# A change to a kernel

A Trainium2 kernel in raw Bass. Each change is traced through the code before it is run; then its result is given, and at the end why.

## The inputs

From the reference program:

~~~python
kernel_name = 'mk_adaln_ffn_d2_seqx_r8_5d5998'
~~~

The reference program's inputs, by name, type and shape:

~~~text
x: float32 [64, 32, 512]
itok_B_8_3872: int32 [64]
itok_B_2_6: int32 [64]
L0_cond_log_dt: float32 [32]
L0_cond_C: float32 [32, 64, 2]
L0_cond_log_A_real: float32 [32, 64]
L0_cond_A_imag: float32 [32, 64]
L0_cond_D: float32 [32]
L0_ffn_weight: float32 [512, 512]
L0_ffn_lora_A: float32 [8, 512, 16]
L0_ffn_lora_B: float32 [8, 16, 512]
L0_ffn_gw1: float32 [32, 512]
L0_ffn_gb1: float32 [32]
L0_ffn_ln_gamma: float32 [32]
L0_ffn_ln_beta: float32 [32]
L0_ffn_gw2: float32 [8, 32]
L0_ffn_gb2: float32 [8]
L1_cond_W_gate: float32 [1376, 512]
L1_cond_W_up: float32 [1376, 512]
L1_cond_W_down: float32 [512, 1376]
L1_cond_A_gate: float32 [1, 16, 16, 512]
L1_cond_B_gate: float32 [1, 16, 1376, 16]
L1_cond_A_up: float32 [1, 16, 16, 512]
L1_cond_B_up: float32 [1, 16, 1376, 16]
L1_cond_A_down: float32 [1, 16, 16, 1376]
L1_cond_B_down: float32 [1, 16, 512, 16]
L1_ffn_gate_w: float32 [16, 512]
L1_ffn_w_gate_up: float32 [16, 256, 512]
L1_ffn_w_down: float32 [16, 512, 128]
L1_ffn_shared_w_gate_up: float32 [1024, 512]
L1_ffn_shared_w_down: float32 [512, 512]
~~~

## The kernel

This version passes the check below. Parts that the changes do not touch are left out, as marked.

~~~python
import concourse.bass as bass
from concourse import mybir
from contextlib import ExitStack
F32 = mybir.dt.float32
F32R = mybir.dt.float32r
I32 = mybir.dt.int32
U32 = mybir.dt.uint32
ALU = mybir.AluOpType
ACT = mybir.ActivationFunctionType
AX_X = mybir.AxisListType.X
P = 128
B, H, D = 64, 32, 512
N = B * H
DC = D // P
NS = 64
RL, QL = 32, D // 32
NT, TW = N // 512, 512
NJ = N // P
BT = TW // H
E0, R0, G0 = 8, 16, 32
# ... lines 21 to 25 left out
E1, I1, S1 = 16, 128, 512
SC = S1 // P
NB = -(-((2 * N + E1 * (P - 1)) // P) // 4) * 4
# ... lines 29 to 38 left out
MAGIC = 12582912.0
# ... lines 40 to 42 left out
def conditioned_blocks(nc, x_heads, s4_par, s4_d, lens, adapters, w0, gw1, gb1_d, lng_d, lnb_d,
                       gw2, gb2_d, w_la, w_st, w_bd, w_sh, gw_d, w_eg, w_ed, out):
    ctx = ExitStack()
    with ctx:
        def sem(name):
            return ctx.enter_context(nc.semaphore(name))
        base = -(-nc.sbuf_base // 32) * 32
        ctx.enter_context(nc.sbuf_tensor("arena", [P, 206 * 256], F32))
        def at(name, kb, cols, dt=F32):
            return nc.alloc_sbuf_tensor_at(name, [P, cols], dt, offset=base + int(kb * 1024))
        bank = [ctx.enter_context(nc.psum_tensor(f"bank{i}", [P, 512], F32)) for i in range(8)]
        ident = at("ident", 0, P)
        ones = at("ones", 0.5, P)
        before = at("before", 1, P)
# ... lines 57 to 59 left out
        slot_u = at("slot_u", 3.25, 2 * NJ, U32)
        gate1 = at("gate1", 3.375, 2 * NJ)
        blk_e = at("blk_e", 3.5, NB, I32)
        tok_id = at("tok_id", 3.75, NJ, U32)
        slot_tok = at("slot_tok", 3.875, NB, U32)
        gwT = at("gwT", 4.25, DC * E1)
        gw1T = at("gw1T", 4.5, DC * G0)
        gb1 = at("gb1", 5, G0)
        lng = at("lng", 5.125, G0)
        lnb = at("lnb", 5.25, G0)
        gb2 = at("gb2", 5.375, E0)
# ... lines 71 to 78 stand in the diff
        y_lo = at("y_lo", 80, DC * TW, F32R)
        toep = at("toep", 88, 2 * CH * D)
# ... lines 81 to 86 left out
        kx = at("kx", 147, 2 * H, I32)
        len_i = at("len_i", 147.25, B, I32)
        ad_i = at("ad_i", 147.5, B, I32)
# ... lines 90 to 93 left out
        a_int = at("a_int", 148.375, AC, I32)
# ... lines 95 to 106 left out
        d_pad = at("d_pad", 185, H * RL)
        d_row = at("d_row", 189, H)
        fine_t = at("fine_t", 190.25, FW)
        zeros = at("zeros", 189.25, P)
        phase = at("phase", 189.75, 2)
        hh = at("hh", 140, NJ * G0)
        hq = at("hq", 142, NJ * G0)
        hT = at("hT", 144, 4 * P)
        rs = at("rs", 146, 8 * NJ)
        ga = at("ga", 146.5, NJ * E0)
        mv = at("mv", 147, NJ * 8)
        mi = at("mi", 147.5, NJ * 8, U32)
        i2 = at("i2", 148, 2 * NJ)
        oh = at("oh", 148.125, 2 * NJ * E0)
        wk = at("wk", 149.125, 2 * NJ * E0)
        cn = at("cn", 150.125, 2 * E0)
        w_te = at("w_te", 150.25, NJ * E0)
        w_exp = at("w_exp", 190, NJ * E0 * R0)
        wT = at("wT", 152, N)
# ... lines 126 to 130 left out
        x1T = at("x1T", 174, NT * DC * TW)
        cT = at("cT", 8, NT * DC * TW)
# ... lines 133 to 152 left out
        sw_hi = at("sw_hi", 70, 2 * SH_W, F32R)
        sw_lo = at("sw_lo", 82, 2 * SH_W, F32R)
        sw_raw = at("sw_raw", 94, 2 * SH_W)
        eg = at("eg", 106, E1 * DC * 2 * I1)
        ed = at("ed", 170, E1 * D)
        lgt = at("lgt", 170, NJ * E1)
        mv1 = at("mv1", 171, NJ * 8)
        mi1 = at("mi1", 171.5, NJ * 8, U32)
        j2 = at("j2", 172, 2 * NJ)
        dl = at("dl", 172.125, 2 * NJ)
        oh1 = at("oh1", 172.5, 2 * NJ * E1)
        ohs = at("ohs", 174.5, NJ * E1)
        sc_a = at("sc_a", 175.5, NJ * E1)
        sc_b = at("sc_b", 176.5, NJ * E1)
        pos1 = at("pos1", 177.5, NJ * E1)
# ... lines 168 to 174 stand in the diff
        c_tok = at("c_tok", 190, 4 * D)
        xg = at("xg", 40, 4 * D)
# ... lines 177 to 185 left out
        x1_dram = nc.dram_tensor("x1_dram", (N, D), F32, kind="Internal").ap()
        c_dram = nc.dram_tensor("c_dram", (N, D), F32, kind="Internal").ap()
        y_dram = nc.dram_tensor("y_dram", (NB * P, D), F32, kind="Internal").ap()
        st_dram = nc.dram_tensor("st_dram", (NB * P, 1), U32, kind="Internal").ap()
# ... lines 190 to 227 left out
        const_done = sem("const_done")
        conv_done = sem("conv_done")
        conv_free = sem("conv_free")
        w0_split = sem("w0_split")
        w0_hi_done = sem("w0_hi_done")
        h_ready = sem("h_ready")
        var_done = sem("var_done")
        sqrt_done = sem("sqrt_done")
        h_norm = sem("h_norm")
        hT_ready = sem("hT_ready")
# ... lines 238 to 243 left out
        w_ready = sem("w_ready")
        wexp_done = sem("wexp_done")
# ... lines 246 to 276 left out
        acthi_done = sem("acthi_done")
        act_split = sem("act_split")
        td_ready = sem("td_ready")
        c_ready = sem("c_ready")
        c_evac = sem("c_evac")
        lgt_ready = sem("lgt_ready")
        ctok_ready = sem("ctok_ready")
# ... lines 284 to 292 stand in the diff
        sw_hi_done = sem("sw_hi_done")
        sw_split = sem("sw_split")
# ... lines 295 to 325 left out
        def over_lags(col, n):
# ... lines 327 to 332 stand in the diff
                   sup_ready: 1, ssilu_done: 1, sprod_done: 1, base_done: 4, sw_split: 4,
# ... lines 334 to 337 left out
        def _(sp):
# ... lines 339 to 342 left out
            sp.dma_start(gw1T[:, :], gw1).then_inc(small_in, 16)
            sp.dma_start(gwT[:, :], gw_d).then_inc(small_in, 16)
# ... lines 345 to 349 left out
            for i in range(4):
                sp.dma_start(gw2bd[G0 * i:G0 * (i + 1), E0 * i:E0 * (i + 1)], gw2).then_inc(small_in, 16)
            sp.dma_start(kpad[:, D:KPW], zeros[0:H, :]).then_inc(kpad_out, 16)
            sp.dma_start(st_dram.rearrange("(p b) o -> p (b o)", p=P), zeros[:, 0:NB].bitcast(U32)).then_inc(list_zero, 16)
# ... lines 354 to 363 left out
            sp.wait_ge(wT_evac, NT)
            sp.dma_start(la_raw[:, :], w_la).then_inc(la_in, 16)
            sp.dma_start(bd_raw[:, :], w_bd).then_inc(bd_in, 16)
            sp.wait_ge(x1_ready, 4 * NT)
# ... lines 368 to 372 left out
            sp.wait_ge(st_used, NT * FC + 2)
            with sp.Fori(0, NT // 2) as it:
                for s in range(2 * SC):
# ... lines 376 to 378 left out
                    if s % SC == 2:
                        sp.wait_ge(csplit, it * 2 * DC + (s // SC + 1) * DC)
                        sp.dma_start(cT[:, bass.ds((it * 2 + s // SC) * (DC * TW), DC * TW)]
# ... lines 382 to 384 left out
            with sp.Fori(0, NB // 4) as it:
# ... lines 386 to 394 left out
        def _(pool):
# ... lines 396 to 400 left out
            def link(ins):
# ... lines 402 to 407 stand in the diff
            g.iota(a_int[:, :], pattern=[[P, AC]], base=0, channel_multiplier=1).then_inc(iota_done, 1)
# ... lines 409 to 415 left out
            link(g.affine_select(out=d_row[0:QL, :], in_=d_row[0:QL, :], compare_op=ALU.is_ge, fill=0.0, base=1 - QL,
# ... lines 417 to 425 left out
            link(g.memset(ident[:, :], 0.0))
            link(g.affine_select(out=ident[:, :], in_=ident[:, :], compare_op=ALU.not_equal, fill=1.0, base=0,
# ... lines 428 to 431 left out
            link(g.iota(e_iota[:, :], pattern=[[1, E1]], base=0, channel_multiplier=0, **allow))
# ... lines 433 to 450 stand in the diff
            for q in c_out:
# ... lines 452 to 455 left out
            for b in range(NB):
                if b >= 4:
                    pool.wait_ge(xgT_ready, b - 3)
                g.indirect_dma_start(out=xg[:, (b % 4) * D:(b % 4 + 1) * D], out_offset=None, in_=c_dram,
                                     in_offset=bass.IndirectOffsetOnAxis(slot_tok[:, b:b + 1], 0),
                                     bounds_check=N - 1).then_inc(xg_in[b % 4], 16)
            for q in y_out:
                pool.wait_ge(q, 16 * (NB // 4 + 1))
            for j in range(NJ):
# ... lines 465 to 467 left out
                g.indirect_dma_start(out=y1[:, u * D:(u + 1) * D], out_offset=None, in_=y_dram,
                                     in_offset=bass.IndirectOffsetOnAxis(slot_u[:, j:j + 1], 0),
                                     bounds_check=NB * P - 1).then_inc(y1_in[u], 16)
                if j >= 4:
                    pool.wait_ge(fma2_done, j - 3)
                g.indirect_dma_start(out=y2[:, u * D:(u + 1) * D], out_offset=None, in_=y_dram,
                                     in_offset=bass.IndirectOffsetOnAxis(slot_u[:, NJ + j:NJ + j + 1], 0),
                                     bounds_check=NB * P - 1).then_inc(y2_in[u], 16)
        @block.scalar
        def _(act):
# ... lines 478 to 482 left out
            a.activation(smv(TANH), smv(AR), ACT.Tanh, scale=0.5).then_inc(tanh_done, 1)
            act.wait_ge(ang_ready, 1)
            a.activation(sn[:, :], ang[:, :], ACT.Sin).then_inc(sin_done, 1)
            a.activation(sh[:, :], ang[:, FW:AW], ACT.Sin, scale=0.5).then_inc(sin_done, 1)
# ... lines 487 to 489 left out
            a.copy(w0_hi[:, :], w0_raw[:, :]).then_inc(w0_hi_done, 1)
            def split_y(t):
                act.wait_ge(y_used, t + 1)
                for c in range(DC):
                    a.copy(y_hi[:, c * TW:(c + 1) * TW], yT[:, bass.ds(t * TW + c * N, TW)]).then_inc(yhi_done, 1)
            act.wait_ge(conv_free, 2 * NG + 4)
            split_y(0)
            act.wait_ge(var_done, 1)
# ... lines 498 to 503 stand in the diff
            def finish_tile(t):
                act.wait_ge(tf_done, t + 2)
                a.copy(t_hi[:, :], t_f[:, :]).then_inc(thi_done, 1)
                if t is not NT - 1:
                    split_y(t + 1)
                else:
                    act.wait_ge(la_in, 16)
                    a.copy(la_hi[:, :], la_raw[:, :]).then_inc(la_hi_done, 1)
                    act.wait_ge(bd_in, 16)
                    a.copy(bd_hi[:, :], bd_raw[:, :]).then_inc(bd_hi_done, 1)
                for m in range(DC):
                    act.wait_ge(x1t_done, t * 4 + (m + 5))
                    a.copy(x1T[:, bass.ds(t * (DC * TW) + m * TW, TW)], x1_t[:, m * TW:(m + 1) * TW]).then_inc(x1t_copied, 1)
                for s in range(4):
                    act.wait_ge(x1tok_ready, t * 4 + (s + 2))
                    act.wait_ge(x1_out[s], t * 16 + 16)
                    a.copy(x1_tok[:, s * D:(s + 1) * D], bank[s % 2][:, :]).then_inc(x1tok_evac, 1)
                    act.wait_ge(x1tok_evac, t * 4 + (s + 3))
                    act.dma_start(x1_dram[bass.ds(t * TW + s * P, P), :], x1_tok[:, s * D:(s + 1) * D]).then_inc(x1_out[s], 16)
            with act.Fori(0, NT - 1) as t:
                finish_tile(t)
            finish_tile(NT - 1)
            def down_lora_hi(it, u):
                for q in range(AC):
                    act.wait_ge(taf_done, it * (2 * LQ) + (LQ * u + 2 * AC + q + 1))
                    a.copy(td_hi[:, q * TW:(q + 1) * TW], ta_f[:, :]).then_inc(tahi_done, 1)
            def evac_c(it, u):
                for m in range(DC):
                    act.wait_ge(c_ready, it * (2 * DC) + (u * DC + m + 1))
                    a.copy(cT[:, bass.ds((it * 2 + u) * (DC * TW) + m * TW, TW)], bank[m][:, :]).then_inc(c_evac, 1)
            def split_x(t):
                for c in range(DC):
                    a.copy(x_hi[:, c * TW:(c + 1) * TW], x1T[:, bass.ds(t * (DC * TW) + c * TW, TW)]).then_inc(xhi_done, 1)
            def hi_gate_up(it, s):
# ... lines 538 to 540 left out
                a.copy(st_hi[:, b * ST_W:b * ST_W + GU], st_raw[:, b * ST_W:b * ST_W + GU]).then_inc(st_hi_done, 1)
            with act.Fori(0, NT // 2) as it:
                for u in range(2):
# ... lines 544 to 551 left out
                    for q in range(2 * AC):
                        act.wait_ge(taf_done, it * (2 * LQ) + (LQ * u + q + 1))
                        a.copy(ta_hi[:, q * TW:(q + 1) * TW], ta_f[:, :]).then_inc(tahi_done, 1)
                    for f in range(FC):
# ... lines 556 to 558 left out
                        a.copy(st_hi[:, b * ST_W + GU:(b + 1) * ST_W],
# ... lines 560 to 566 left out
                        a.copy(act_hi[:, b * TW:(b + 1) * TW], prod_s[:, :]).then_inc(acthi_done, 1)
                down_lora_hi(it, 1)
# ... lines 569 to 582 stand in the diff
                act.wait_ge(sup_ready, it * (2 * SC) + max(s, 1))
                a.copy(sw_hi[:, b * SH_W:b * SH_W + SGU], sw_raw[:, b * SH_W:b * SH_W + SGU]).then_inc(sw_hi_done, 1)
            with act.Fori(0, NT // 2) as it:
                shared_hi_gate_up(it, 0)
                for u in range(2):
                    t = it * 2 + u
                    act.wait_ge(sup_ready, it * (2 * SC) + (u * SC + 1))
                    for c in range(DC):
                        a.copy(x_hi[:, c * TW:(c + 1) * TW], cT[:, bass.ds(t * (DC * TW) + c * TW, TW)]).then_inc(chi_done, 1)
                    for i in range(SC):
# ... lines 593 to 597 left out
                        a.copy(sw_hi[:, b * SH_W + SGU:(b + 1) * SH_W],
# ... lines 599 to 602 left out
                        a.copy(act_hi[:, b * TW:(b + 1) * TW], prod_s[:, :]).then_inc(sacthi_done, 1)
            def evac_x(b4, u, k):
                act.wait_ge(xgT_ready, b4 + (u + 1))
                a.copy(xgT[:, (u % 4) * D:(u % 4 + 1) * D], bank[u % 2][:, :]).then_inc(xgT_evac, 1)
# ... lines 607 to 622 left out
        def _(dve):
            v = nc.vector
            count = [0]
            def link(ins):
                count[0] += 1
                ins.then_inc(dve_step, 1)
                dve.wait_ge(dve_step, count[0])
# ... lines 630 to 707 left out
            link(v.tensor_scalar(a_int[:, :], a_int[:, :], 4, None, ALU.logical_shift_right))
# ... lines 709 to 717 left out
            v.tensor_tensor(w0_lo[:, :], w0_raw[:, :], w0_hi[:, :].bitcast(F32), ALU.subtract).then_inc(w0_split, 1)
            mask_h = mask_len[:, :].rearrange("p (m b) -> p m b", m=DC).unsqueeze(1).broadcast_to([P, 2, DC, B])
            y_heads = yT[:, :].rearrange("p (m b h) -> p h m b", m=DC, b=B)
# ... lines 721 to 727 left out
            def split_y(t):
                for c in range(DC):
                    cs = slice(c * TW, (c + 1) * TW)
                    dve.wait_ge(yhi_done, t * DC + (c + 1))
# ... lines 732 to 743 stand in the diff
            link(v.tensor_reduce(rsv(MU), h3(hh[:, :]), AX_X, ALU.add))
            link(v.tensor_scalar(rsv(MU), rsv(MU), 1.0 / G0, None, ALU.mult))
            link(v.tensor_tensor(h3(hh[:, :]), h3(hh[:, :]), over_k(rsv(MU), G0), ALU.subtract))
            link(v.tensor_tensor(hq[:, :], hh[:, :], hh[:, :], ALU.mult))
            link(v.tensor_reduce(rsv(VAR), h3(hq[:, :]), AX_X, ALU.add))
            v.tensor_scalar(rsv(VAR), rsv(VAR), 1.0 / G0, 1e-5, ALU.mult, ALU.add).then_inc(var_done, 1)
# ... lines 750 to 755 left out
            link(v.tensor_tensor(h3(hh[:, :]), h3(hh[:, :]), over_k(rsv(RC), G0), ALU.mult))
            link(v.tensor_tensor(h3(hh[:, :]), h3(hh[:, :]), over_j(lng[:, :]), ALU.mult))
            link(v.tensor_tensor(h3(hh[:, :]), h3(hh[:, :]), over_j(lnb[:, :]), ALU.add))
# ... lines 759 to 762 left out
            link(v.tensor_tensor(h3(ga[:, :]), h3(bank[2][:, 0:NJ * E0]), over_j(gb2[:, :]), ALU.add))
            for j in range(NJ):
                last = v.max(mv[:, 8 * j:8 * j + 8], ga[:, E0 * j:E0 * j + E0])
            link(last)
            for j in range(NJ):
                last = v.max_index(mi[:, 8 * j:8 * j + 8], mv[:, 8 * j:8 * j + 8], ga[:, E0 * j:E0 * j + E0])
# ... lines 769 to 772 left out
            v.tensor_tensor(rsv(DL), mv3[:, 0, :], mv3[:, 1, :], ALU.subtract).then_inc(dl_ready, 1)
            v.tensor_tensor(oh[:, :].rearrange("p (x e) -> p x e", e=E0),
                            i2[:, :].unsqueeze(2).broadcast_to([P, 2 * NJ, E0]),
                            e_iota[:, 0:E0].unsqueeze(1).broadcast_to([P, 2 * NJ, E0]), ALU.is_equal).then_inc(oh_ready, 1)
# ... lines 777 to 780 left out
            link(v.tensor_tensor(wk[:, :].rearrange("p (x e) -> p x e", e=E0), oh[:, :].rearrange("p (x e) -> p x e", e=E0),
                                 i2[:, :].unsqueeze(2).broadcast_to([P, 2 * NJ, E0]), ALU.mult))
            dve.wait_ge(cnt_ready, 1)
            link(v.tensor_reduce(cn[:, :].rearrange("p (k e) -> p k e", k=2),
                                 bank[2][:, NJ * E0:3 * NJ * E0].rearrange("p (k j e) -> p k e j", k=2, j=NJ), AX_X, ALU.add))
            link(v.tensor_scalar(cn[:, :], cn[:, :], float(CAP0), 1.0 / R0, ALU.is_le, ALU.mult))
            for k in range(2):
# ... lines 788 to 793 stand in the diff
                v.tensor_tensor(t_f[:, :], bank[3][:, :], wT[:, bass.ds(t * TW, TW)], ALU.mult).then_inc(tf_done, 1)
                dve.wait_ge(thi_done, t + 1)
                v.tensor_tensor(t_lo[:, :], t_f[:, :], t_hi[:, :].bitcast(F32), ALU.subtract).then_inc(tsplit, 1)
                if t is not NT - 1:
                    split_y(t + 1)
                else:
                    dve.wait_ge(la_hi_done, 1)
                    v.tensor_tensor(la_lo[:, :], la_raw[:, :], la_hi[:, :].bitcast(F32), ALU.subtract).then_inc(la_split, 1)
                    dve.wait_ge(bd_hi_done, 1)
                    v.tensor_tensor(bd_lo[:, :], bd_raw[:, :], bd_hi[:, :].bitcast(F32), ALU.subtract).then_inc(bd_split, 1)
                dve.wait_ge(x1tok_ready, t * 4 + 1)
                for m in range(DC):
                    dve.wait_ge(x1_ready, t * DC + (m + 1))
                    dve.wait_ge(x1t_copied, t * DC + (m + 1))
                    v.tensor_tensor(x1_t[:, m * TW:(m + 1) * TW].rearrange("p (b g h) -> p b g h", g=NG, h=CH),
                                    bank[4 + m][:, :].rearrange("p (b g h) -> p b g h", g=NG, h=CH),
                                    xh[:, :, m, :, bass.ds(t * BT, BT)].rearrange("p g h b -> p b g h"),
                                    ALU.add).then_inc(x1t_done, 1)
            dve.wait_ge(wT_evac, NT)
            with dve.Fori(0, NT - 1) as t:
                finish_tile(t)
            finish_tile(NT - 1)
            def mask_lora(it, u, q, src):
                m = mask_ad[:, bass.ds(it * (2 * BT) + ((q % AC) * B + u * BT), BT)]
                v.tensor_tensor(ta_f[:, :].rearrange("p (b h) -> p b h", b=BT), src[:, :].rearrange("p (b h) -> p b h", b=BT),
                                m.unsqueeze(2).broadcast_to([P, BT, H]), ALU.mult).then_inc(taf_done, 1)
            def lora_lo(it, u, q, dst, hi_part):
                dve.wait_ge(tahi_done, it * (2 * LQ) + (LQ * u + q + 1))
                v.tensor_tensor(dst, ta_f[:, :], hi_part.bitcast(F32), ALU.subtract).then_inc(ta_split, 1)
# ... lines 823 to 828 left out
            def lo_part(it, s, part, w):
# ... lines 830 to 833 left out
                v.tensor_tensor(st_lo[:, sl], st_raw[:, sl], st_hi[:, sl].bitcast(F32), ALU.subtract).then_inc(st_split, 1)
            TA_BANK = [bank[4], bank[5], bank[0], bank[1]]
            with dve.Fori(0, NT // 2) as it:
                for u in range(2):
                    t = it * 2 + u
                    for c in range(DC):
                        cs = slice(c * TW, (c + 1) * TW)
                        dve.wait_ge(xhi_done, t * DC + (c + 1))
                        v.tensor_tensor(x_lo[:, cs], x1T[:, bass.ds(t * (DC * TW) + c * TW, TW)], x_hi[:, cs].bitcast(F32),
                                        ALU.subtract).then_inc(xsplit, 1)
                    if u == 0:
                        for q in x1_out:
                            dve.wait_ge(q, 16 * NT + 16)
# ... lines 847 to 853 left out
                    for f in range(FC):
# ... lines 855 to 863 left out
                        v.tensor_tensor(act_lo[:, b * TW:(b + 1) * TW], prod_s[:, :], act_hi[:, b * TW:(b + 1) * TW].bitcast(F32),
                                        ALU.subtract).then_inc(act_split, 1)
                        dve.wait_ge(act_split, it * (2 * FC) + (s + 1))
                down_lora(it, 1)
            dve.wait_ge(lgt_ready, 1)
            link(v.tensor_copy(lgt[:, :], bank[6][:, 0:NJ * E1]))
            for j in range(NJ):
                last = v.max(mv1[:, 8 * j:8 * j + 8], lgt[:, E1 * j:E1 * j + E1])
            link(last)
            for j in range(NJ):
                last = v.max_index(mi1[:, 8 * j:8 * j + 8], mv1[:, 8 * j:8 * j + 8], lgt[:, E1 * j:E1 * j + E1])
# ... lines 875 to 877 left out
            link(v.tensor_tensor(oh1[:, :].rearrange("p (x e) -> p x e", e=E1),
                                 j2[:, :].unsqueeze(2).broadcast_to([P, 2 * NJ, E1]),
                                 e_iota[:, :].unsqueeze(1).broadcast_to([P, 2 * NJ, E1]), ALU.is_equal))
# ... lines 881 to 929 stand in the diff
                dve.wait_ge(sw_hi_done, it * (4 * SC) + (2 * s + part + 1))
                v.tensor_tensor(sw_lo[:, sl], sw_raw[:, sl], sw_hi[:, sl].bitcast(F32), ALU.subtract).then_inc(sw_split, 1)
            def shared_base(it, u, r):
# ... lines 933 to 935 left out
                row = cT[:, bass.ds(j * D + r * D, D)]
                v.tensor_tensor(row, bank[r][:, :], row, ALU.add).then_inc(base_done, 1)
            with dve.Fori(0, NT // 2) as it:
                shared_lo(it, 0, 0)
                for u in range(2):
                    t = it * 2 + u
                    for c in range(DC):
                        cs = slice(c * TW, (c + 1) * TW)
                        dve.wait_ge(chi_done, t * DC + (c + 1))
                        v.tensor_tensor(x_lo[:, cs], cT[:, bass.ds(t * (DC * TW) + c * TW, TW)], x_hi[:, cs].bitcast(F32),
                                        ALU.subtract).then_inc(csplit, 1)
# ... lines 947 to 949 left out
                    for i in range(SC):
# ... lines 951 to 959 left out
                        v.tensor_tensor(act_lo[:, b * TW:(b + 1) * TW], prod_s[:, :], act_hi[:, b * TW:(b + 1) * TW].bitcast(F32),
                                        ALU.subtract).then_inc(sact_split, 1)
# ... lines 962 to 984 left out
            for j in range(NJ):
# ... lines 986 to 990 left out
                v.scalar_tensor_tensor(out=fin[:, us], in0=y1[:, us], scalar=gate1[:, j:j + 1],
                                       in1=cT[:, j * D:(j + 1) * D], op0=ALU.mult, op1=ALU.add).then_inc(fma1_done, 1)
# ... lines 993 to 997 left out
        def _(pe):
            mm = nc.tensor.matmul
            def split3(o, w_hi, w_lo, x_hi_, x_lo_, start, stop):
                mm(o, w_hi, x_hi_, start=start, stop=False)
                mm(o, w_hi, x_lo_, start=False, stop=False)
                return mm(o, w_lo, x_hi_, start=False, stop=stop)
            pe.wait_ge(table_done, 2)
            for h in range(H):
                i, c = h // (H // 2), (h % (H // 2)) * RL
                last = mm(bank[i][0:QL, c:c + RL], coarse[:, h * QL:(h + 1) * QL], fine_t[:, h * RL:(h + 1) * RL],
# ... lines 1008 to 1013 left out
            with pe.Fori(0, NG // 2) as it:
                for u in range(2):
                    pe.wait_ge(toep_in[u], it * 16 + 16)
                    for pr in range(2):
                        pe.wait_ge(conv_free, it * 4 + (2 * u + pr + 1))
                        for h2 in range(2):
                            hh_ = 2 * pr + h2
                            for d in range(DC):
                                i0 = (u * CH + hh_) * D + D - P * (d + 1)
                                last = mm(bank[2 * u + pr][:, h2 * DC * B + d * B:(h2 + 1) * DC * B],
                                          toep[:, i0:i0 + P], x5[:, bass.ds(it * 2 + u, 1), 0:DC - d, hh_, :],
                                          start=(d == 0), stop=(d == DC - 1), skip_group_check=True)
                        last.then_inc(conv_done, 1)
            pe.wait_ge(conv_free, 2 * NG + 4)
            pe.wait_ge(small_in, 16 * SMALL_LOADS)
            for j in range(NJ):
                for m in range(DC):
                    last = mm(bank[0][:, G0 * j:G0 * (j + 1)], yT[:, m * N + j * P:m * N + (j + 1) * P],
                              gw1T[:, m * G0:(m + 1) * G0], start=(m == 0), stop=(m == DC - 1))
            last.then_inc(h_ready, 1)
# ... lines 1034 to 1040 stand in the diff
                    pe.wait_ge(ysplit, t * DC + (c + 1))
# ... lines 1042 to 1047 stand in the diff
                        cs = slice(c * TW, (c + 1) * TW)
# ... lines 1049 to 1059 stand in the diff
                    for m in range(DC):
                        last = nc.tensor.transpose(bank[s % 2][:, m * P:(m + 1) * P],
# ... lines 1062 to 1068 stand in the diff
                last = nc.tensor.transpose(bank[1][:, i * P:(i + 1) * P], hh[:, i * P:(i + 1) * P], ident[:, :])
            last.then_inc(hT_ready, 1)
            pe.wait_ge(hT_evac, 1)
            for i in range(4):
                last = mm(bank[2][:, 4 * E0 * i:4 * E0 * (i + 1)], hT[:, i * P:(i + 1) * P], gw2bd[:, :], start=True, stop=True)
# ... lines 1074 to 1080 stand in the diff
                last = nc.tensor.transpose(bank[(j // 4) % 3][:, (j % 4) * P:(j % 4 + 1) * P],
                                           w_exp[:, j * P:(j + 1) * P], ident[:, :])
                if j % 4 == 3:
# ... lines 1084 to 1092 stand in the diff
                t = it * 2 + u
                for q in range(2 * AC):
                    if q >= 2:
                        pe.wait_ge(c_evac, t * DC + (q - 1))
# ... lines 1097 to 1104 left out
            def gate_or_up(it, s, which):
                b = s % 2
                u = s // FC
                for c in range(DC + AC):
                    w0c = b * ST_W + which * GA_W + c * P
# ... lines 1110 to 1113 left out
                    else:
                        q = which * AC + c - DC
# ... lines 1116 to 1121 left out
            def down(it, s):
# ... lines 1123 to 1133 left out
                for m in range(DC):
                    if f == 0 and m >= 2:
                        pe.wait_ge(c_evac, (it * 2 + u) * DC + (m + 1))
# ... lines 1137 to 1140 left out
            with pe.Fori(0, NT // 2) as it:
# ... lines 1142 to 1160 left out
                            last = split3(bank[m][:, :], bd_hi[:, bs], bd_lo[:, bs], td_hi[:, ts], td_lo[:, ts], False, q == AC - 1)
                        last.then_inc(c_ready, 1)
            def c_at(j, m):
                o = (j // 4) * DC * TW + m * TW + (j % 4) * P
                return cT[:, o:o + P]
            pe.wait_ge(c_evac, NT * DC + 4)
            for j in range(NJ):
                for m in range(DC):
                    last = mm(bank[6][:, E1 * j:E1 * (j + 1)], c_at(j, m), gwT[:, m * E1:(m + 1) * E1],
                              start=(m == 0), stop=(m == DC - 1))
            last.then_inc(lgt_ready, 1)
            for j in range(NJ):
                if j >= 6:
                    pe.wait_ge(ctok_evac, j - 5)
                for m in range(DC):
                    last = nc.tensor.transpose(bank[j % 6][:, m * P:(m + 1) * P], c_at(j, m), ident[:, :])
                last.then_inc(ctok_ready, 1)
            pe.wait_ge(ohs_ready, 1)
            mm(bank[7][:, 0:NJ * E1], before[:, :], ohs[:, :], start=True, stop=True).then_inc(pos_ready, 1)
            mm(bank[7][:, NJ * E1:2 * NJ * E1], ones[:, :], ohs[:, :], start=True, stop=True).then_inc(pos_ready, 1)
            pe.wait_ge(ctok_evac, NJ)
            def shared_down(it, s):
# ... lines 1183 to 1187 left out
                for r in range(4):
# ... lines 1189 to 1191 left out
                    mm(bank[r][:, :], act_hi[:, xs], sw_hi[:, ws], start=(i == 0), stop=False)
                    mm(bank[r][:, :], act_hi[:, xs], sw_lo[:, ws], start=False, stop=False)
                    last = mm(bank[r][:, :], act_lo[:, xs], sw_hi[:, ws], start=False, stop=(i == SC - 1))
                    if i == SC - 1:
                        last.then_inc(base_ready, 1)
            with pe.Fori(0, NT // 2) as it:
# ... lines 1198 to 1218 left out
            pe.wait_ge(blk_ready, 1)
# ... lines 1220 to 1237 left out
            def turn_h(b4, u):
# ... lines 1239 to 1241 left out
                nc.tensor.transpose(bank[4][:, 0:P], eh[:, q * I1:(q + 1) * I1], ident[:, :]).then_inc(ehT_ready, 1)
# ... lines 1243 to 1323 left out
~~~

## The check

Each version is built for the chip and then run in the instruction-level simulator with its race detector on. The run must end, and the outputs must be finite and agree with the reference within bounds. A version can fail by a data race, a semaphore race, a deadlock, NaN or inf, wrong values, a read of memory that it has not written, or a refusal by the build. The simulator fills memory that was never written with NaN and refuses most reads of bytes that still belong to an earlier tile. The race detector takes semaphore waits and drains, with what follows from them, as order. Queue order serves between TensorE's matmuls and transposes, except in the row-tile case below; on another engine it does not order a compute instruction's write after an earlier compute instruction's read, whatever the distance. It also counts as data races, when nothing orders them, two engines on one PSUM bank and 32-partition quadrant, reads included; two matmuls from different row tiles of one tiling mode into one bank and quadrant; and two Pool instructions in which different Q7 cores both read or both write the same 16 partitions, the cores being counted from each operand's start partition. A wait on an engine's compute instruction covers its earlier compute instructions. Most reads of SBUF or PSUM bytes last written under another tensor's name are refused, padding included.

## Change 1, to the kernel above

~~~diff
--- before.py
+++ after.py
@@ -71,8 +71,7 @@
         gw2bd = at("gw2bd", 5.5, 4 * E0)
         b_iota = at("b_iota", 5.75, NB)
         list_u = at("list_u", 6, 2 * NJ, U32)
-        slot_b = at("slot_b", 6.125, 2 * NJ, U32)
-        slot_bf = at("slot_bf", 6.25, 2 * NJ)
+        slot_b = at("slot_b", 6.125, 2 * NJ)
         xT = at("xT", 8, NG * DC * CH * B)
         yT = at("yT", 40, DC * N)
         y_hi = at("y_hi", 72, DC * TW, F32R)
@@ -168,7 +167,6 @@
         tot1 = at("tot1", 178.5, NJ * E1)
         ohp = at("ohp", 179.5, 2 * NJ * E1)
         nbk = at("nbk", 181.5, 8 * E1)
-        nbi = at("nbi", 182, E1, I32)
         bcmp = at("bcmp", 182.25, NB * E1)
         ebf = at("ebf", 185.5, NB)
         slf = at("slf", 185.75, 2 * NJ)
@@ -284,9 +282,9 @@
         ctok_evac = sem("ctok_evac")
         ohs_ready = sem("ohs_ready")
         pos_ready = sem("pos_ready")
+        pos_evac = sem("pos_evac")
         dl1_ready = sem("dl1_ready")
         th1_ready = sem("th1_ready")
-        slots_ready = sem("slots_ready")
         blk_ready = sem("blk_ready")
         chi_done = sem("chi_done")
         csplit = sem("csplit")
@@ -327,6 +325,16 @@
             return col.unsqueeze(2).broadcast_to([P, H, n])
         def over_heads(col):
             return col.unsqueeze(1).broadcast_to([P, H, col.shape[1]])
+        def h3(tile):
+            return tile.rearrange("p (j k) -> p j k", j=NJ)
+        def over_k(col, k):
+            return col.unsqueeze(2).broadcast_to([P, NJ, k])
+        def over_j(row):
+            return row.unsqueeze(1).broadcast_to([P, NJ, row.shape[1]])
+        def repeat_weights(copy, half):
+            n = NJ * E0 // 2
+            return copy(w_exp[:, half * n * R0:(half + 1) * n * R0].rearrange("p (j r) -> p j r", r=R0),
+                        w_te[:, half * n:(half + 1) * n].unsqueeze(2).broadcast_to([P, n, R0]))
         GU, SGU = 2 * GA_W, 2 * DC * P
         CREDITS = {conv_free: 4, conv_done: 4, y_used: 1, tf_done: 1, x1t_done: 4, x1t_copied: 4, x1tok_ready: 1,
                    x1tok_evac: 2, up_ready: 1, silu_done: 1, prod_done: 1, c_evac: 4, st_split: 4, st_used: 2,
@@ -402,6 +410,12 @@
                 count[0] += 1
                 ins.then_inc(pool_step, 1)
                 pool.wait_ge(pool_step, count[0])
+            def fold(t, total):
+                w = E1 // 2
+                while w > 1:
+                    link(g.tensor_tensor(t[:, :, 0:w], t[:, :, 0:w], t[:, :, w:2 * w], ALU.add))
+                    w //= 2
+                link(g.tensor_tensor(total, t[:, :, 0], t[:, :, 1], ALU.add))
             g.iota(r_iota[:, :], pattern=[[-1, RL]], base=RL - 1, channel_multiplier=0, **allow).then_inc(iota_done, 1)
             g.iota(q_iota[:, :], pattern=[[-RL, QL]], base=RL * (QL - 1), channel_multiplier=0, **allow).then_inc(iota_done, 1)
             g.iota(l_iota[:, :], pattern=[[P, DC]], base=P - 1, channel_multiplier=-1, **allow).then_inc(iota_done, 1)
@@ -433,18 +447,56 @@
             link(g.iota(b_iota[:, :], pattern=[[1, NB]], base=0, channel_multiplier=0, **allow))
             link(g.iota(tok_id[:, :], pattern=[[P, NJ]], base=0, channel_multiplier=1))
             pool.sem_inc(const_done, 1)
-            pool.wait_ge(w_ready, 1)
-            g.tensor_copy(w_exp[:, :].rearrange("p (j r) -> p j r", r=R0),
-                          w_te[:, :].unsqueeze(2).broadcast_to([P, NJ * E0, R0])).then_inc(wexp_done, 1)
             pool.wait_ge(c_ready, 4 * NT)
             g.dma_start(eg[:, :], w_eg).then_inc(eg_in, 16)
-            pool.wait_ge(slots_ready, 1)
+            pool.wait_ge(pos_evac, 2)
+            src, dst = tot1, sc_a
+            for d in (1, 2, 4, 8):
+                w = d * E1
+                g.tensor_copy(dst[:, 0:w], src[:, 0:w])
+                link(g.tensor_tensor(dst[:, w:], src[:, w:], src[:, 0:NJ * E1 - w], ALU.add))
+                src, dst = dst, (sc_b if dst is sc_a else sc_a)
+            incl = src
+            link(g.tensor_tensor(pos1[:, :], pos1[:, :], incl[:, :], ALU.add))
+            link(g.tensor_tensor(pos1[:, :], pos1[:, :], tot1[:, :], ALU.subtract))
+            cntv = incl[:, (NJ - 1) * E1:NJ * E1]
+            nb = [nbk[:, i * E1:(i + 1) * E1] for i in range(8)]
+            link(g.tensor_scalar(nb[0], cntv, (P - 1) / 2, 1.0 / P, ALU.add, ALU.mult))
+            link(g.tensor_scalar(nb[0], nb[0], MAGIC, None, ALU.add))
+            link(g.tensor_scalar(nb[0], nb[0], -MAGIC, None, ALU.add))
+            si = 0
+            for i, d in enumerate((1, 2, 4, 8)):
+                g.tensor_copy(nb[i + 1][:, 0:d], nb[si][:, 0:d])
+                link(g.tensor_tensor(nb[i + 1][:, d:], nb[si][:, d:], nb[si][:, 0:E1 - d], ALU.add))
+                si = i + 1
+            link(g.tensor_tensor(nb[5], nb[4], nb[0], ALU.subtract))
+            link(g.tensor_scalar(nb[5], nb[5], float(P), None, ALU.mult))
+            link(g.tensor_tensor(h3(pos1[:, :]), h3(pos1[:, :]), over_j(nb[5]), ALU.add))
+            for k in range(2):
+                link(g.tensor_tensor(ohp[:, k * NJ * E1:(k + 1) * NJ * E1], oh1[:, k * NJ * E1:(k + 1) * NJ * E1],
+                                     pos1[:, :], ALU.mult))
+            fold(ohp[:, :].rearrange("p (x e) -> p x e", e=E1), slf[:, :])
+            link(g.tensor_copy(slot_u[:, :], slf[:, :]))
+            link(g.tensor_scalar(slot_b[:, :], slf[:, :], -(P - 1) / 2, 1.0 / P, ALU.add, ALU.mult))
+            link(g.tensor_scalar(slot_b[:, :], slot_b[:, :], MAGIC, None, ALU.add))
+            link(g.tensor_scalar(slot_b[:, :], slot_b[:, :], -MAGIC, -float(P * NB - 1), ALU.add, ALU.mult))
+            link(g.tensor_scalar(slf[:, :], slf[:, :], float(NB), None, ALU.mult))
+            link(g.tensor_tensor(slf[:, :], slf[:, :], slot_b[:, :], ALU.add))
+            link(g.tensor_copy(list_u[:, :], slf[:, :]))
             pool.wait_ge(list_zero, 16)
             for k in range(2):
                 for j in range(NJ):
                     g.indirect_dma_start(out=st_dram, out_offset=bass.IndirectOffsetOnAxis(list_u[:, k * NJ + j:k * NJ + j + 1], 0),
                                          in_=tok_id[:, j:j + 1], in_offset=None,
                                          bounds_check=NB * P - 1).then_inc(list_out, 16)
+            link(g.tensor_tensor(bcmp[:, :].rearrange("p (b e) -> p b e", e=E1),
+                                 b_iota[:, :].unsqueeze(2).broadcast_to([P, NB, E1]),
+                                 nb[4].unsqueeze(1).broadcast_to([P, NB, E1]), ALU.is_ge))
+            fold(bcmp[:, :].rearrange("p (b e) -> p b e", e=E1), ebf[:, :])
+            link(g.tensor_scalar(blk_e[:, :], ebf[:, :], float(E1 - 1), None, ALU.min))
+            pool.wait_ge(th1_ready, 1)
+            link(g.tensor_scalar(gate1[:, 0:NJ], dl[:, NJ:2 * NJ], 0.5, 0.5, ALU.mult, ALU.add))
+            g.tensor_scalar(gate1[:, NJ:2 * NJ], dl[:, NJ:2 * NJ], -0.5, 0.5, ALU.mult, ALU.add).then_inc(blk_ready, 1)
             pool.wait_ge(list_out, 32 * NJ)
             g.dma_start(slot_tok[:, :], st_dram.rearrange("(p b) o -> p (b o)", p=P)).then_inc(list_in, 16)
             pool.wait_ge(blk_ready, 1)
@@ -498,6 +550,8 @@
             a.activation(rsv(SD), rsv(VAR), ACT.Sqrt).then_inc(sqrt_done, 1)
             act.wait_ge(dl_ready, 1)
             a.activation(rsv(TH), rsv(DL), ACT.Tanh, scale=0.5).then_inc(th_ready, 1)
+            act.wait_ge(w_ready, 1)
+            repeat_weights(a.copy, 1).then_inc(wexp_done, 1)
             for i in range(NT):
                 act.wait_ge(wT_ready, i + 1)
                 a.copy(wT[:, i * TW:(i + 1) * TW], bank[i % 3][:, :]).then_inc(wT_evac, 1)
@@ -569,14 +623,18 @@
                 evac_c(it, 1)
             for j in range(NJ):
                 u = j % 4
+                if j == 9:
+                    act.wait_ge(dl1_ready, 1)
+                    a.activation(dl[:, NJ:2 * NJ], dl[:, 0:NJ], ACT.Tanh, scale=0.5).then_inc(th1_ready, 1)
                 act.wait_ge(ctok_ready, j + 1)
                 if j >= 4:
                     act.wait_ge(c_out[u], 16 * (j // 4))
                 a.copy(c_tok[:, u * D:(u + 1) * D], bank[j % 6][:, :]).then_inc(ctok_evac, 1)
                 act.wait_ge(ctok_evac, j + 1)
                 act.dma_start(c_dram[j * P:(j + 1) * P, :], c_tok[:, u * D:(u + 1) * D]).then_inc(c_out[u], 16)
-            act.wait_ge(dl1_ready, 1)
-            a.activation(dl[:, NJ:2 * NJ], dl[:, 0:NJ], ACT.Tanh, scale=0.5).then_inc(th1_ready, 1)
+            for which, dst in ((0, pos1), (1, tot1)):
+                act.wait_ge(pos_ready, which + 1)
+                a.copy(dst[:, :], bank[7][:, which * NJ * E1:(which + 1) * NJ * E1]).then_inc(pos_evac, 1)
             def shared_hi_gate_up(it, s):
                 b = s % 2
                 act.wait_ge(sw_in[b], it * (16 * SC) + 16 * (s // 2 + 1))
@@ -732,12 +790,6 @@
                     v.tensor_tensor(y_lo[:, cs], yT[:, bass.ds(t * TW + c * N, TW)], y_hi[:, cs].bitcast(F32),
                                     ALU.subtract).then_inc(ysplit, 1)
             split_y(0)
-            def h3(tile):
-                return tile.rearrange("p (j k) -> p j k", j=NJ)
-            def over_k(col, k):
-                return col.unsqueeze(2).broadcast_to([P, NJ, k])
-            def over_j(row):
-                return row.unsqueeze(1).broadcast_to([P, NJ, row.shape[1]])
             dve.wait_ge(small_in, 16 * SMALL_LOADS)
             dve.wait_ge(h_ready, 1)
             link(v.tensor_tensor(h3(hh[:, :]), h3(bank[0][:, :]), over_j(gb1[:, :]), ALU.add))
@@ -788,6 +840,8 @@
                 wk_k = h3(wk[:, k * NJ * E0:(k + 1) * NJ * E0])
                 link(v.tensor_tensor(wk_k, wk_k, over_j(cn[:, k * E0:(k + 1) * E0]), ALU.mult))
             v.tensor_tensor(w_te[:, :], wk[:, 0:NJ * E0], wk[:, NJ * E0:2 * NJ * E0], ALU.add).then_inc(w_ready, 1)
+            dve.wait_ge(w_ready, 1)
+            repeat_weights(v.tensor_copy, 0).then_inc(wexp_done, 1)
             xh = xT[:, :].rearrange("p (g c h b) -> p g c h b", g=NG, c=DC, h=CH)
             def finish_tile(t):
                 dve.wait_ge(t_ready, t + 1)
@@ -881,49 +935,6 @@
             v.tensor_tensor(ohs[:, :], oh1[:, 0:NJ * E1], oh1[:, NJ * E1:2 * NJ * E1], ALU.add).then_inc(ohs_ready, 1)
             mv4 = mv1[:, :].rearrange("p (j k) -> p k j", k=8)
             v.tensor_tensor(dl[:, 0:NJ], mv4[:, 0, :], mv4[:, 1, :], ALU.subtract).then_inc(dl1_ready, 1)
-            dve.wait_ge(pos_ready, 2)
-            v.tensor_copy(pos1[:, :], bank[7][:, 0:NJ * E1])
-            link(v.tensor_copy(tot1[:, :], bank[7][:, NJ * E1:2 * NJ * E1]))
-            src, dst = tot1, sc_a
-            for d in (1, 2, 4, 8):
-                w = d * E1
-                v.tensor_copy(dst[:, 0:w], src[:, 0:w])
-                link(v.tensor_tensor(dst[:, w:], src[:, w:], src[:, 0:NJ * E1 - w], ALU.add))
-                src, dst = dst, (sc_b if dst is sc_a else sc_a)
-            incl = src
-            link(v.tensor_tensor(pos1[:, :], pos1[:, :], incl[:, :], ALU.add))
-            link(v.tensor_tensor(pos1[:, :], pos1[:, :], tot1[:, :], ALU.subtract))
-            cntv = incl[:, (NJ - 1) * E1:NJ * E1]
-            link(v.tensor_scalar(nbi[:, :], cntv, float(P - 1), None, ALU.add))
-            link(v.tensor_scalar(nbi[:, :], nbi[:, :], 7, None, ALU.logical_shift_right))
-            nb = [nbk[:, i * E1:(i + 1) * E1] for i in range(8)]
-            link(v.tensor_copy(nb[0], nbi[:, :]))
-            si = 0
-            for i, d in enumerate((1, 2, 4, 8)):
-                v.tensor_copy(nb[i + 1][:, 0:d], nb[si][:, 0:d])
-                link(v.tensor_tensor(nb[i + 1][:, d:], nb[si][:, d:], nb[si][:, 0:E1 - d], ALU.add))
-                si = i + 1
-            link(v.tensor_tensor(nb[5], nb[4], nb[0], ALU.subtract))
-            link(v.tensor_scalar(nb[5], nb[5], float(P), None, ALU.mult))
-            link(v.tensor_tensor(h3(pos1[:, :]), h3(pos1[:, :]), over_j(nb[5]), ALU.add))
-            for k in range(2):
-                link(v.tensor_tensor(ohp[:, k * NJ * E1:(k + 1) * NJ * E1], oh1[:, k * NJ * E1:(k + 1) * NJ * E1],
-                                     pos1[:, :], ALU.mult))
-            link(v.tensor_reduce(slf[:, :], ohp[:, :].rearrange("p (x e) -> p x e", e=E1), AX_X, ALU.add))
-            link(v.tensor_copy(slot_u[:, :], slf[:, :]))
-            link(v.tensor_scalar(slot_b[:, :], slot_u[:, :], 7, None, ALU.logical_shift_right))
-            link(v.tensor_copy(slot_bf[:, :], slot_b[:, :]))
-            link(v.tensor_scalar(slf[:, :], slf[:, :], float(NB), None, ALU.mult))
-            v.scalar_tensor_tensor(out=list_u[:, :], in0=slot_bf[:, :], scalar=-float(P * NB - 1), in1=slf[:, :],
-                                   op0=ALU.mult, op1=ALU.add).then_inc(slots_ready, 1)
-            link(v.tensor_tensor(bcmp[:, :].rearrange("p (b e) -> p b e", e=E1),
-                                 b_iota[:, :].unsqueeze(2).broadcast_to([P, NB, E1]),
-                                 nb[4].unsqueeze(1).broadcast_to([P, NB, E1]), ALU.is_ge))
-            link(v.tensor_reduce(ebf[:, :], bcmp[:, :].rearrange("p (b e) -> p b e", e=E1), AX_X, ALU.add))
-            link(v.tensor_scalar(blk_e[:, :], ebf[:, :], float(E1 - 1), None, ALU.min))
-            dve.wait_ge(th1_ready, 1)
-            v.tensor_scalar(gate1[:, 0:NJ], dl[:, NJ:2 * NJ], 0.5, 0.5, ALU.mult, ALU.add)
-            v.tensor_scalar(gate1[:, NJ:2 * NJ], dl[:, NJ:2 * NJ], -0.5, 0.5, ALU.mult, ALU.add).then_inc(blk_ready, 1)
             def shared_lo(it, s, part):
                 b = s % 2
                 sl = slice(b * SH_W, b * SH_W + SGU) if part == 0 else slice(b * SH_W + SGU, (b + 1) * SH_W)
@@ -1034,7 +1045,7 @@
             def w0m(part, c, m):
                 return part[:, c * D + m * P:c * D + (m + 1) * P]
             A0, B0 = DC * D, DC * D + DC * P
-            def start_tile(t):
+            def lora_a0(t):
                 pe.wait_ge(tf_done, t + 1)
                 for c in range(DC):
                     cs = slice(c * TW, (c + 1) * TW)
@@ -1042,6 +1053,7 @@
                     last = split3(bank[3][:, :], w0_hi[:, A0 + c * P:A0 + (c + 1) * P], w0_lo[:, A0 + c * P:A0 + (c + 1) * P],
                                   y_hi[:, cs], y_lo[:, cs], c == 0, c == DC - 1)
                 last.then_inc(t_ready, 1)
+            def main_product(t):
                 for m in range(DC):
                     pe.wait_ge(x1t_done, t * DC + (m + 1))
                     for c in range(DC):
@@ -1049,11 +1061,12 @@
                         last = split3(bank[4 + m][:, :], w0m(w0_hi, c, m), w0m(w0_lo, c, m), y_hi[:, cs], y_lo[:, cs],
                                       c == 0, False)
                 last.then_inc(y_used, 1)
-            def finish_tile(t):
+            def lora_b0(t):
                 pe.wait_ge(tsplit, t + 1)
                 for m in range(DC):
                     split3(bank[4 + m][:, :], w0_hi[:, B0 + m * P:B0 + (m + 1) * P], w0_lo[:, B0 + m * P:B0 + (m + 1) * P],
                            t_hi[:, :], t_lo[:, :], False, True).then_inc(x1_ready, 1)
+            def turn_x1(t):
                 pe.wait_ge(x1t_done, t * DC + (DC + 4))
                 for s in range(4):
                     pe.wait_ge(x1tok_evac, t * 4 + (s + 1))
@@ -1062,7 +1075,8 @@
                                                    x1_t[:, m * TW + s * P:m * TW + (s + 1) * P], ident[:, :])
                     last.then_inc(x1tok_ready, 1)
             pe.wait_ge(w0_split, 1)
-            start_tile(0)
+            lora_a0(0)
+            main_product(0)
             pe.wait_ge(const_done, 4)
             pe.wait_ge(h_norm, 1)
             for i in range(4):
@@ -1074,7 +1088,7 @@
             last.then_inc(g_ready, 1)
             pe.wait_ge(oh_ready, 1)
             mm(bank[2][:, NJ * E0:3 * NJ * E0], ones[:, :], oh[:, :], start=True, stop=True).then_inc(cnt_ready, 1)
-            pe.wait_ge(wexp_done, 1)
+            pe.wait_ge(wexp_done, 2)
             for j in range(NJ):
                 if j == 12:
                     pe.wait_ge(wT_evac, 1)
@@ -1084,9 +1098,12 @@
                     last.then_inc(wT_ready, 1)
             pe.wait_ge(wT_evac, NT)
             with pe.Fori(0, NT - 1) as t:
-                finish_tile(t)
-                start_tile(t + 1)
-            finish_tile(NT - 1)
+                lora_b0(t)
+                lora_a0(t + 1)
+                turn_x1(t)
+                main_product(t + 1)
+            lora_b0(NT - 1)
+            turn_x1(NT - 1)
             pe.wait_ge(la_split, 1)
             pe.wait_ge(x1tok_evac, 4 * NT + 2)
             def lora_a(it, u):
~~~

### Trace

1. Hunks in order.
   - `slot_b` becomes F32 at 6.125 KB; `slot_bf` and `nbi` go.
   - `pos_evac` is added and `slots_ready` removed.
   - `h3`, `over_k`, `over_j` move up, and `repeat_weights` is new.
   - Pool gains `fold` and the whole slot computation (`pos1`, `tot1`, `sc_a`, `sc_b`, `nbk`, `ohp`, `slf`, `slot_u`, `slot_b`, `list_u`, `bcmp`, `ebf`, `blk_e`, `gate1`), with `blk_ready` on its last write. It loses the `w_exp` copy.
   - ACT copies half of `w_exp`, runs the last tanh at `j == 9`, and copies `bank[7]` into `pos1` and `tot1`.
   - DVE copies the other half of `w_exp` and loses the slot block.
   - PE splits `start_tile` and `finish_tile` into four functions, reorders them, and waits `wexp_done` for 2.

2. Space and names. `slot_b` is 32 × 4 = 128 bytes, 6.125 to 6.25 KB, which is its old extent. The removed names have no reader in the printed lines. `slot_b` is written whole by the first `tensor_scalar` before it is read.

3. Rounding in place of shifts. For a count 128q + r, `(cnt + 63.5) / 128` is q + 0.496 at r = 0, q + 0.504 at r = 1 and q + 1.488 at r = 127. Adding and subtracting `MAGIC` gives q, q+1 and q+1, the old ceiling. For a slot 128b + r, (r − 63.5)/128 stays within ±0.496, so b results. NB is 48: the list index is 48(128b + r) − 6143b = 48r + b. The largest product, 6143 × 48 = 294864, is exact in fp32. Values hold.

4. `fold` takes widths 8, 4, 2, then adds columns 0 and 1. Sixteen columns are summed, each step linked by `pool_step`. The output of a step has the same address as its first input, elementwise. Every operand starts at partition 0, so each core keeps its own partitions. No operand is in PSUM, which the Trainium skill's PSUM page forbids to GpSimd; the PSUM reads were given to ACT.

5. `w_exp`. n = 16·8/2 = 64, so half 0 covers columns 0 to 1023 and half 1 covers 1024 to 2047, disjoint. DVE waits `w_ready` on its own write; ACT waits it too. `wexp_done` reaches 2 only when both engines have finished, and PE waits for 2. Could ACT block? `w_ready` needs `th_ready`, which ACT issues earlier, and `cnt_ready`, which PE gives before its `wexp_done` wait. No cycle.

6. PE order in the tile loop. At t = 0: `lora_b0(0)` needs `tsplit`; `lora_a0(1)` needs `tf_done` 2 (one credit plus tile 0) and the `ysplit` of tile 1. DVE issues that split before it waits for the x1 results, and ACT's `split_y(1)` needs `y_used` 2, given by `main_product(0)` plus a credit. `lora_a0(1)` overwrites bank 3 only after `tf_done` 2, so after DVE's read. `main_product(1)` waits `x1t_done` 5 and up, that is tile 0's adds with the four credits. `y_hi` is replaced only after `main_product(t)`, which now follows `lora_a0(t)`. In the last trip t = 2 the same counts apply for tile 3, and the trailing calls finish it. `t_hi` for tile 1 needs a new `tf_done`, which follows `lora_a0(1)`, queued after `lora_b0(0)`. This closes.

7. Tanh at `j == 9`. ACT waits `dl1_ready`, which DVE gives after `lgt_ready` and its own work. PE gives `lgt_ready` before the transposes. DVE does not wait for `ctok_evac` in the printed lines, so there is no cycle. Pool waits `th1_ready` before it reads `dl`.

8. Pool's inputs. `oh1` is linked on DVE before `ohs_ready`; PE waits that, ACT waits PE, Pool waits `pos_evac` 2. The scratch lies within the old `x1T` range, 174 to 206 KB; DVE's and ACT's reads of `x1T` precede the same chain. `blk_ready` now sits on Pool's last write, and Pool's own wait covers its reads before what follows.

9. ACT's reads of `bank[7]`. The question is whether ACT can touch the bank while PE writes it. PE issues
   `mm(bank[7][:, 0:NJ * E1], before[:, :], ohs[:, :], ...).then_inc(pos_ready, 1)`
   and directly after it
   `mm(bank[7][:, NJ * E1:2 * NJ * E1], ones[:, :], ohs[:, :], ...).then_inc(pos_ready, 1)`.
   Columns 0 to 255 and 256 to 511 form one 2 KiB bank, and both outputs cover all four quadrants. ACT runs
   `act.wait_ge(pos_ready, which + 1)` and then the copy.
   For `which = 0` the threshold is 1. That is met when the first matmul completes, and the second has no wait between it and the first. ACT then reads `bank[7][:, 0:256]` while PE may be writing `bank[7][:, 256:512]`.

10. Does something else order them? The only wait PE has nearby before the second matmul is `ohs_ready`, from DVE. `pe.wait_ge(ctok_evac, NJ)` comes after it. On the ACT side, its last waits before the copy are `ctok_ready` 16, `c_out[3]` 48 and `ctok_evac` 16, which say nothing of the second matmul. The removed DVE code had `dve.wait_ge(pos_ready, 2)` ahead of both reads; the split threshold dropped that for the first one. Disjoint columns do not help: the Trainium skill's PSUM page states that a TensorE write and a ScalarE read in one bank and quadrant collide whatever the columns. The check counts that pair as a data race, reads included.

11. Part of the shared loop is in left-out lines. The printed chain through `sw_hi_done` and `sw_split` places ACT's copies ahead of DVE's splits.

12. Weighing. Arithmetic, `w_exp`, the tile-loop order and the tanh all close. The remaining fault is the unordered pair on bank 7: the first ACT copy against the second matmul. No semaphore orders it on any schedule, and it comes before the slot work is consumed. The forecast is a PSUM bank conflict, reported as a data race.

Verdict before the run: it fails with a data race (chance of passing: 4 in 100).

### Result

The version was refused by the build.

~~~text
AssertionError: tensor_tensor on nc.gpsimd: is_ge with in0 dt.float32, in1 dt.float32 and out dt.float32 has no Pool-engine datapath: with a floating-point out the Pool engine runs only pow, or add, subtract and mult on floating-point inputs (neuron-cc: NCC_IBIR766 "the Pool engine only supports pow/add/subtract/mult for float TensorTensor", or NCC_IXCG966 / NCC_IXCG083 when in0 is a 32- or 64-bit integer); use nc.vector.tensor_tensor
  line 1338, in kernel: conditioned_blocks(nc, out=o, **args)
  line 402, in conditioned_blocks: @block.gpsimd
  line 492, in _: link(g.tensor_tensor(bcmp[:, :].rearrange("p (b e) -> p b e", e=E1),
~~~

## Trying a fix

The message names an fp32 `is_ge` `tensor_tensor` on `nc.gpsimd`; its line 492 is the `bcmp` compare. Change 1 moved that compare from `v` to `g`, whose float `tensor_tensor` runs only pow, add, subtract and mult. Trace step 4 checked addresses and PSUM, not the operation. The result must be 1 where block b is at or past `nb[4]`. Subtracting first and comparing with 0 in a `tensor_scalar` gives that exactly for small integers and keeps the work on Pool; a move to DVE would need another handoff. The other printed `g.tensor_tensor` calls use add, subtract or mult. The refusal hid the fault of trace step 9, so ACT must also wait for both `pos_ready` increments before its first read of `bank[7]`.

~~~diff
--- before.py
+++ after.py
@@ -492,5 +492,6 @@
             link(g.tensor_tensor(bcmp[:, :].rearrange("p (b e) -> p b e", e=E1),
                                  b_iota[:, :].unsqueeze(2).broadcast_to([P, NB, E1]),
-                                 nb[4].unsqueeze(1).broadcast_to([P, NB, E1]), ALU.is_ge))
+                                 nb[4].unsqueeze(1).broadcast_to([P, NB, E1]), ALU.subtract))
+            link(g.tensor_scalar(bcmp[:, :], bcmp[:, :], 0.0, None, ALU.is_ge))
             fold(bcmp[:, :].rearrange("p (b e) -> p b e", e=E1), ebf[:, :])
             link(g.tensor_scalar(blk_e[:, :], ebf[:, :], float(E1 - 1), None, ALU.min))
@@ -634,5 +635,5 @@
                 act.dma_start(c_dram[j * P:(j + 1) * P, :], c_tok[:, u * D:(u + 1) * D]).then_inc(c_out[u], 16)
             for which, dst in ((0, pos1), (1, tot1)):
-                act.wait_ge(pos_ready, which + 1)
+                act.wait_ge(pos_ready, 2)
                 a.copy(dst[:, :], bank[7][:, which * NJ * E1:(which + 1) * NJ * E1]).then_inc(pos_evac, 1)
             def shared_hi_gate_up(it, s):
~~~

The subtract is on the permitted list, and its sign gives the old 0 or 1 before `fold`. Both steps are linked and need no new space or semaphore. Waiting for 2 puts both matmuls before both ACT reads, and PE issues them without needing ACT's copies. The main risk is Pool refusing `is_ge`, or the following `min`, in `tensor_scalar`; a smaller one is a conflict in left-out lines over reused scratch. Chance of passing: 80 in 100.

The patched version passed the check.

The run confirms that the build accepts `is_ge` and `min` in Pool's `tensor_scalar` and that the whole version passes; it was not run on a chip. The subtract and compare cure the refusal and keep the slot work on Pool, at the price of one more linked instruction. The wait for 2 gives up only an overlap of the first `bank[7]` copy with the second matmul. No run tested that hunk alone, so the passing run does not by itself prove the race.

## Why change 1 failed

The deciding rule is the build's, from the refusal: an operation that is legal on one engine may have no datapath on another, and for floats Pool's `tensor_tensor` offers arithmetic but no comparison. Before the change the same line was issued as `v.tensor_tensor`, so the rule did not touch it. The choice of engine alone made the line illegal.

On a chip. The build refuses this version, so no program exists and nothing reaches a chip.

The trace in hindsight. Step 4 left the gap. It tested Pool's moved work for partitions and PSUM operands, and named no ALU operation but the additions in `fold`. Its sentence that the output of a step has the address of its first input is false for the last step of `fold`, which writes `total`; that slip did not decide the result. No step visited the line ending in `ALU.is_ge))`. The author's own use of `fold` for `tensor_reduce` and of `MAGIC` rounding for `logical_shift_right` hinted at a narrower set of operations on Pool.

Step 8 placed the scratch in the old `x1T` range, but of what Pool writes there, `slot_b` and `list_u` lie outside it, as do the results `slot_u`, `gate1` and `blk_e`.

Steps 9 and 10 hold on the printed code: the threshold of 1 left the first copy unordered against the second matmul. No run showed that race, because the build stopped first and the patched version already waits for 2. Step 12 called it the remaining fault, which was false, so the verdict named the wrong kind of failure.

To carry over. When elementwise work moves from DVE to Pool, check each instruction's ALU operation together with its input and output dtypes against what that Pool instruction accepts. Checking memory space and partitions is not enough: a float `is_ge` is refused in `tensor_tensor`, while the build accepted it in `tensor_scalar`.
